# Reordering of expert steps, weight fetches and input turns around the last block's residual, feature transpose and first MLP layer

A Trainium2 kernel in Tile, reviewed for correctness before it was run.

## The reference

~~~python
import numpy as np
import jax
import jax.numpy as jnp
def _softmax(x, axis=-1):
    return jax.nn.softmax(x, axis=axis)
def _gelu(x):
    return jax.nn.gelu(x, approximate=True)
def _silu(x):
    return jax.nn.silu(x)
def _sigmoid(x):
    return jax.nn.sigmoid(x)
def _layernorm(x, axis=-1, eps=1e-5):
    m = jnp.mean(x, axis=axis, keepdims=True)
    v = jnp.var(x, axis=axis, keepdims=True)
    return (x - m) / jnp.sqrt(v + eps)
def _scatter_add(tgt, idx, src, axis=0):
    return tgt.at[idx].add(src)
def _segment_sum(src, seg, n):
    return jax.ops.segment_sum(src, seg, n)
kernel_name = 'mk_vit_tower_d1_tok_img256_e98e00'
def setup_inputs(seed: int = 0):
    np.random.seed(seed)
    _w = jnp.asarray
    def _rec_inputs():
        import jax
        import jax.numpy as jnp
        _rk = jax.random.key(seed)
        x = (-7.10856e-05 + 0.999911 * jax.random.normal(jax.random.fold_in(_rk, 1), (4, 64, 512, 64), jnp.float32))
        return x
    x = _rec_inputs()
    def _L0_tok_setup():
        import jax, jax.numpy as jnp
        import numpy as np
        PATCH_LEN = 16
        STRIDE = 8
        PAD = 8
        key = jax.random.key(seed)
        k1, k2 = jax.random.split(key)
        x = jax.random.normal(k1, (32, 64, 512, 64), dtype=jnp.float32)
        in_feat = 64 * (PATCH_LEN // 2 + 1) * 2
        W = jax.random.normal(k2, (256, in_feat), dtype=jnp.float32) * 0.02
        return {'x': x, 'W': W}
    _L0_tok_all = _L0_tok_setup()
    _L0_tok_in = {k: v for k, v in _L0_tok_all.items() if k in ('W', )}
    del _L0_tok_all
    def _L0_attn_setup():
        import jax, jax.numpy as jnp
        import numpy as np
        B, T, D = (8, 8192, 256)
        H = 4 * D
        def _layernorm(x, g, b, eps=1e-05):
            mu = jnp.mean(x, axis=-1, keepdims=True)
            var = jnp.var(x, axis=-1, keepdims=True)
            return (x - mu) / jnp.sqrt(var + eps) * g + b
        key = jax.random.key(seed)
        ks = jax.random.split(key, 16)
        s = 1.0 / np.sqrt(D)
        sh = 1.0 / np.sqrt(H)
        u = lambda k, shape, lim: jax.random.uniform(k, shape, jnp.float32, -lim, lim)
        return {'x': jax.random.normal(ks[0], (B, T, D), jnp.float32), 'Wq': u(ks[1], (D, D), s), 'bq': u(ks[2], (D,), s), 'Wk': u(ks[3], (D, D), s), 'bk': u(ks[4], (D,), s), 'Wv': u(ks[5], (D, D), s), 'bv': u(ks[6], (D,), s), 'decay': jnp.full((D,), 0.9, jnp.float32), 'ln1_g': jnp.ones((D,), jnp.float32), 'ln1_b': jnp.zeros((D,), jnp.float32), 'W1': u(ks[7], (H, D), s), 'b1': u(ks[8], (H,), s), 'W2': u(ks[9], (D, H), sh), 'b2': u(ks[10], (D,), sh), 'ln2_g': jnp.ones((D,), jnp.float32), 'ln2_b': jnp.zeros((D,), jnp.float32)}
    _L0_attn_all = _L0_attn_setup()
    _L0_attn_in = {k: v for k, v in _L0_attn_all.items() if k in ('Wq', 'bq', 'Wk', 'bk', 'Wv', 'bv', 'decay', 'ln1_g', 'ln1_b', 'W1', 'b1', 'W2', 'b2', 'ln2_g', 'ln2_b', )}
    del _L0_attn_all
    def _L0_ffn_setup():
        import jax, jax.numpy as jnp
        import numpy as np
        NUM_EXPERTS = 8
        TOP_K = 2
        B, S, D = (8, 8192, 256)
        def _moe(tokens, router_w, w1, b1, w2, b2):
            N = tokens.shape[0]
            E = router_w.shape[0]
            logits = tokens.astype(jnp.float32) @ router_w.astype(jnp.float32).T
            probs = jax.nn.softmax(logits, axis=-1)
            rw, re = jax.lax.top_k(probs, TOP_K)
            if TOP_K > 1:
                rw = rw / jnp.maximum(rw.sum(-1, keepdims=True), 1e-12)
            rw = rw.astype(tokens.dtype)
            combine = jnp.zeros((N, E), tokens.dtype).at[jnp.arange(N)[:, None], re].set(rw)
            out = tokens
            for e in range(E):
                h = jax.nn.gelu(tokens @ w1[e] + b1[e], approximate=False)
                y = h @ w2[e] + b2[e]
                out = out + combine[:, e:e + 1] * y
            return out
        key = jax.random.key(seed)
        ks = jax.random.split(key, 4)
        scale = 1.0 / np.sqrt(D).astype(np.float32)
        return {'input_embeddings': jax.random.normal(ks[0], (B, S, D), jnp.float32), 'router_w': jax.random.normal(ks[1], (NUM_EXPERTS, D), jnp.float32) * scale, 'w1': jax.random.normal(ks[2], (NUM_EXPERTS, D, D), jnp.float32) * scale, 'b1': jnp.zeros((NUM_EXPERTS, D), jnp.float32), 'w2': jax.random.normal(ks[3], (NUM_EXPERTS, D, D), jnp.float32) * scale, 'b2': jnp.zeros((NUM_EXPERTS, D), jnp.float32)}
    _L0_ffn_all = _L0_ffn_setup()
    _L0_ffn_in = {k: v for k, v in _L0_ffn_all.items() if k in ('router_w', 'w1', 'b1', 'w2', 'b2', )}
    del _L0_ffn_all
    return {
        "x": x,
        "L0_tok_W": _L0_tok_in["W"],
        "L0_attn_Wq": _L0_attn_in["Wq"],
        "L0_attn_bq": _L0_attn_in["bq"],
        "L0_attn_Wk": _L0_attn_in["Wk"],
        "L0_attn_bk": _L0_attn_in["bk"],
        "L0_attn_Wv": _L0_attn_in["Wv"],
        "L0_attn_bv": _L0_attn_in["bv"],
        "L0_attn_decay": _L0_attn_in["decay"],
        "L0_attn_ln1_g": _L0_attn_in["ln1_g"],
        "L0_attn_ln1_b": _L0_attn_in["ln1_b"],
        "L0_attn_W1": _L0_attn_in["W1"],
        "L0_attn_b1": _L0_attn_in["b1"],
        "L0_attn_W2": _L0_attn_in["W2"],
        "L0_attn_b2": _L0_attn_in["b2"],
        "L0_attn_ln2_g": _L0_attn_in["ln2_g"],
        "L0_attn_ln2_b": _L0_attn_in["ln2_b"],
        "L0_ffn_router_w": _L0_ffn_in["router_w"],
        "L0_ffn_w1": _L0_ffn_in["w1"],
        "L0_ffn_b1": _L0_ffn_in["b1"],
        "L0_ffn_w2": _L0_ffn_in["w2"],
        "L0_ffn_b2": _L0_ffn_in["b2"],
    }
def reference(x, L0_tok_W, L0_attn_Wq, L0_attn_bq, L0_attn_Wk, L0_attn_bk, L0_attn_Wv, L0_attn_bv, L0_attn_decay, L0_attn_ln1_g, L0_attn_ln1_b, L0_attn_W1, L0_attn_b1, L0_attn_W2, L0_attn_b2, L0_attn_ln2_g, L0_attn_ln2_b, L0_ffn_router_w, L0_ffn_w1, L0_ffn_b1, L0_ffn_w2, L0_ffn_b2):
    import jax
    import jax.numpy as jnp
    def _L0_tok_ref(x, W):
        import jax, jax.numpy as jnp
        import numpy as np
        PATCH_LEN = 16
        STRIDE = 8
        PAD = 8
        B, C, T, V = x.shape
        xp = jnp.pad(x, ((0, 0), (0, 0), (0, PAD), (0, 0)), mode='edge')
        Tp = T + PAD
        N = (Tp - PATCH_LEN) // STRIDE + 1
        idx = jnp.arange(N)[:, None] * STRIDE + jnp.arange(PATCH_LEN)[None, :]
        patches = xp[:, :, idx, :]
        patches = jnp.transpose(patches, (0, 4, 2, 3, 1))
        xf = jnp.fft.rfft(patches, axis=-2, norm='ortho')
        F = xf.shape[-2]
        x_real = xf.real.reshape(B, V, N, F * C)
        x_imag = xf.imag.reshape(B, V, N, F * C)
        x_emb = jnp.concatenate([x_real, x_imag], axis=-1)
        x_emb = x_emb @ W.T
        return x_emb.reshape(B, V * N, -1)
    def _L0_attn_ref(x, Wq, bq, Wk, bk, Wv, bv, decay, ln1_g, ln1_b, W1, b1, W2, b2, ln2_g, ln2_b):
        import jax, jax.numpy as jnp
        import numpy as np
        B, T, D = (8, 8192, 256)
        H = 4 * D
        def _layernorm(x, g, b, eps=1e-05):
            mu = jnp.mean(x, axis=-1, keepdims=True)
            var = jnp.var(x, axis=-1, keepdims=True)
            return (x - mu) / jnp.sqrt(var + eps) * g + b
        h = _layernorm(x, ln1_g, ln1_b)
        q = h @ Wq.T + bq
        k = h @ Wk.T + bk
        v = h @ Wv.T + bv
        kv = jnp.transpose(k * v, (1, 0, 2))
        qs = jnp.transpose(q, (1, 0, 2))
        def step(mem, inp):
            kv_t, q_t = inp
            mem = decay * mem + kv_t
            return (mem, q_t * mem)
        mem0 = jnp.zeros((x.shape[0], x.shape[2]), x.dtype)
        _, ret = jax.lax.scan(step, mem0, (kv, qs))
        x = x + jnp.transpose(ret, (1, 0, 2))
        h2 = _layernorm(x, ln2_g, ln2_b)
        mlp = jax.nn.relu(h2 @ W1.T + b1) @ W2.T + b2
        return x + mlp
    def _L0_ffn_ref(input_embeddings, router_w, w1, b1, w2, b2):
        import jax, jax.numpy as jnp
        import numpy as np
        NUM_EXPERTS = 8
        TOP_K = 2
        B, S, D = (8, 8192, 256)
        def _moe(tokens, router_w, w1, b1, w2, b2):
            N = tokens.shape[0]
            E = router_w.shape[0]
            logits = tokens.astype(jnp.float32) @ router_w.astype(jnp.float32).T
            probs = jax.nn.softmax(logits, axis=-1)
            rw, re = jax.lax.top_k(probs, TOP_K)
            if TOP_K > 1:
                rw = rw / jnp.maximum(rw.sum(-1, keepdims=True), 1e-12)
            rw = rw.astype(tokens.dtype)
            combine = jnp.zeros((N, E), tokens.dtype).at[jnp.arange(N)[:, None], re].set(rw)
            out = tokens
            for e in range(E):
                h = jax.nn.gelu(tokens @ w1[e] + b1[e], approximate=False)
                y = h @ w2[e] + b2[e]
                out = out + combine[:, e:e + 1] * y
            return out
        b, s, d = input_embeddings.shape
        tokens = input_embeddings.reshape(b * s, d)
        return _moe(tokens, router_w, w1, b1, w2, b2).reshape(b, s, d)
    h = _L0_tok_ref(x, L0_tok_W)
    h = h + _L0_attn_ref(_layernorm(h, axis=-1), L0_attn_Wq, L0_attn_bq, L0_attn_Wk, L0_attn_bk, L0_attn_Wv, L0_attn_bv, L0_attn_decay, L0_attn_ln1_g, L0_attn_ln1_b, L0_attn_W1, L0_attn_b1, L0_attn_W2, L0_attn_b2, L0_attn_ln2_g, L0_attn_ln2_b)
    h = h + _L0_ffn_ref(_layernorm(h, axis=-1), L0_ffn_router_w, L0_ffn_w1, L0_ffn_b1, L0_ffn_w2, L0_ffn_b2)
    return h
~~~

## The kernel before

This version read memory that it had not written, or went out of bounds:

~~~text
RuntimeError: Attempt to read data for sbuf tensor w_19202 (id: 2483) accessed memory that's potentially conflicting with
  - w_18420 (line 694, id: 2375)
~~~

Parts that the change does not touch are left out, as marked.

~~~python
from contextlib import ExitStack
from itertools import zip_longest
import numpy as np
import concourse.bass as bass
import concourse.tile as tile
from concourse import mybir
from concourse.bass import ts
from concourse.masks import make_identity
from concourse._compat import with_exitstack
F32 = mybir.dt.float32
I32 = mybir.dt.int32
U16 = mybir.dt.uint16
BF16 = mybir.dt.bfloat16
AF = mybir.ActivationFunctionType
ALU = mybir.AluOpType
AX = mybir.AxisListType
P = 128
PATCH, STRIDE = 16, 8
NF = PATCH // 2 + 1
EPS = 1e-5
TERMS = [
    list(range(0, NF, 2)) + [NF + f for f in range(2, NF - 1, 2)],
    list(range(1, NF, 2)) + [NF + f for f in range(1, NF - 1, 2)],
]
CH = len(TERMS[0]) // 2
# ... lines 26 to 42 left out
):
    nc = tc.nc
    B, NBLK, _, XW = x.shape
    D = wtok.shape[2]
    C = P // 2
    H = w1.shape[1]
    E = rw.shape[1]
    KD, KH = D // P, H // P
    J = STRIDE // 2
    TT = 4
    G = P // TT
    BLK = TT * P
    U = TT // 2
    NV = 8
    NQ = XW // (J * NV) // TT
    S = 2 * P
    NW = wex.shape[1]
    NB = B * NBLK
    NTOK = NB * BLK
    RW = D + 4
    FIRST, DIFF, SECOND, NUMBER = D, D + 1, D + 2, D + 3
    NS = NB - 1
    PERB = 2 * BLK // S
    FULL = [max(0, PERB * n - (E - 1)) for n in range(NS)]
    FULL.append(PERB * NS + E - 1)
    REG = NTOK + S
    ROWS = E * REG
    KMAX = FULL[NS] - FULL[NS - 1]
    const = ctx.enter_context(tc.tile_pool(name="const", bufs=1))
    early = ExitStack()
    emb = early.enter_context(tc.tile_pool(name="emb", bufs=1, side="right"))
    xpool = early.enter_context(tc.tile_pool(name="xp", bufs=1, side="right"))
    p_mm = ctx.enter_context(tc.tile_pool(name="p_mm", bufs=4, space=bass.MemoryType.PSUM))
    p_tm = ctx.enter_context(tc.tile_pool(name="p_tm", bufs=3, space=bass.MemoryType.PSUM))
    p_sm = ctx.enter_context(tc.tile_pool(name="p_sm", bufs=1, space=bass.MemoryType.PSUM))
    ident = const.tile([P, P], F32)
    make_identity(nc, ident)
    for _ in range(2):
        ps = p_mm.tile([P, TT, P], F32, name="mm")
        for t in range(TT):
            nc.tensor.transpose(ps[:, t, :], ident, ident)
    def load_x(i):
        xb = xpool.tile([P, XW], F32, name="xb")
        nc.sync.dma_start(out=xb, in_=x[i // NBLK, i % NBLK])
        return xb
    wu = emb.tile([P, 5, J, D], F32)
    with tc.tile_pool(name="prep", bufs=1) as prep:
        cf = prep.tile([P, J, 2 * CH * 2], F32)
        nc.sync.dma_start(out=cf, in_=coef)
        wf = prep.tile([P, 2, CH, D], F32)
# ... lines 93 to 96 left out
        same = prep.tile([P, C], F32)
        nc.vector.tensor_tensor(same, ident[:, :C], ident[:, C:], ALU.add)
        shape = [P, 2 * CH * 2, C]
        mix = prep.tile([P, J, 2 * CH * 2, C], F32)
# ... lines 101 to 107 left out
        for j in range(J):
            ps = p_mm.tile([P, 2, D], F32, name="mm")
# ... lines 110 to 124 left out
    vec = const.tile([P, vecs.shape[1]], F32)
    nc.sync.dma_start(out=vec, in_=vecs)
    wqkv_sb = const.tile([P, 3, KD, D], F32)
    nc.sync.dma_start(out=wqkv_sb, in_=wqkv.rearrange("w (k p) d -> p w k d", p=P))
    w1_sb = const.tile([P, KD, H], F32)
    nc.sync.dma_start(out=w1_sb, in_=w1.rearrange("(k p) h -> p k h", p=P))
    w2_sb = const.tile([P, KH, D], F32)
    nc.sync.dma_start(out=w2_sb, in_=w2.rearrange("(k p) d -> p k d", p=P))
    rw_sb = const.tile([P, KD, G], F32)
    nc.gpsimd.memset(rw_sb, 0.0)
    nc.sync.dma_start(out=rw_sb[:, :, :E], in_=rw.rearrange("(k p) e -> p k e", p=P))
    mb2_sb = const.tile([P, D], F32)
    nc.sync.dma_start(out=mb2_sb, in_=mb2.partition_broadcast(P))
    rc = const.tile([P, 2, P], BF16)
    with tc.tile_pool(name="marks", bufs=1) as marks:
        rc_f = marks.tile([P, 2, P], F32)
        nc.sync.dma_start(out=rc_f, in_=route_c)
        nc.gpsimd.tensor_copy(rc, rc_f)
    mhalf = const.tile([P, 2, TT], F32)
    nc.gpsimd.memset(mhalf, -0.5)
    key0 = const.tile([P, TT, E], F32)
    for e in range(E):
        nc.gpsimd.memset(key0[:, :, e : e + 1], float(E - e))
    tile_f = const.tile([P, KMAX], F32)
    nc.gpsimd.iota(tile_f, pattern=[[1, KMAX]], base=0, channel_multiplier=0, allow_small_or_imprecise_dtypes=True)
    ones_e = const.tile([P, E], F32)
    nc.gpsimd.memset(ones_e, 1.0)
    euler = const.tile([P, TT], F32)
    nc.gpsimd.memset(euler, float(np.e))
    first = const.tile([P, E + 1], F32)
    for e in range(E + 1):
        nc.gpsimd.memset(first[:, e : e + 1], float(e * REG + (S if e < E else 0)))
    ends = const.tile([P, E + 1], F32)
# ... lines 158 to 160 left out
    row_f = const.tile([P, 2], F32)
    nc.gpsimd.iota(row_f, pattern=[[P, 2]], base=0, channel_multiplier=1, allow_small_or_imprecise_dtypes=True)
    aside = const.tile([P, 2], F32)
    nc.gpsimd.iota(aside, pattern=[[P, 2]], base=NTOK, channel_multiplier=1, allow_small_or_imprecise_dtypes=True)
    taken = const.tile([P, E], F32)
    nc.gpsimd.memset(taken, 0.0)
    none = const.tile([P, 2, RW], F32)
# ... lines 168 to 171 left out
    dram = ctx.enter_context(tc.tile_pool(name="dram", bufs=1, space=bass.MemoryType.DRAM))
    one = ctx.enter_context(tc.tile_pool(name="one", bufs=1))
    two = ctx.enter_context(tc.tile_pool(name="two", bufs=2))
    three = ctx.enter_context(tc.tile_pool(name="three", bufs=3))
    four = ctx.enter_context(tc.tile_pool(name="four", bufs=4))
    six = ctx.enter_context(tc.tile_pool(name="six", bufs=6))
    five = ctx.enter_context(tc.tile_pool(name="five", bufs=5))
    twelve = ctx.enter_context(tc.tile_pool(name="twelve", bufs=12))
    small = ctx.enter_context(tc.tile_pool(name="small", bufs=2))
# ... lines 181 to 203 left out
    class Norm:
        def __init__(self):
            self.st = small.tile([P, TT, 6], F32, name="st")
            self.mv = small.tile([P, TT, 2], F32, name="mv")
# ... lines 208 to 210 left out
        def factors_here(self):
            self.rstd = small.tile([P, 1, TT], F32, name="rstd1")
# ... lines 213 to 221 left out
        def factors(self, twice=False):
            n = 2 if twice else 1
            self.rstd = small.tile([P, n, TT], F32, name=f"rstd{n}")
# ... lines 225 to 240 left out
    def to_features(dst, src):
        for k in range(KD):
            ps = p_mm.tile([P, BLK], F32, name="mm")
# ... lines 244 to 248 left out
    class Turn:
        def split(self, src):
            planes = one.tile([P, TT, 2 * D], U16, name="planes")
# ... lines 252 to 254 left out
        def start(self, planes):
            self.turned = one.tile([P, TT, 2, KD, P], U16, name="turned")
            n = TT // len(planes)
            for j, plane in enumerate(planes):
                to = self.turned[:, j * n : (j + 1) * n]
                nc.sync.dma_start(out=to.rearrange("p t i k q -> p (t i k) q"), in_=plane, transpose=True)
        def join(self, dst, copy):
            for k in range(KD):
# ... lines 263 to 265 left out
    def feature_mm(w, rhs, m):
        ps = p_mm.tile([P, BLK], F32, name="mm")
# ... lines 268 to 272 left out
    carry = const.tile([P, KD], F32)
    EARLY = 6
    class Block:
        def __init__(self, i):
            self.i = i
        def differences(self, xb):
# ... lines 279 to 284 left out
            self.xv = emb.tile([P, 5, w, NQ], F32, name="xv")
# ... lines 286 to 301 left out
        def embed(self):
            xv = self.xv.rearrange("p i (j w) n -> p i j (w n)", j=J)
            self.h = three.tile([P, TT, D], F32, name="h")
            h = [self.h[:, t, :] for t in range(TT)]
            def products(which):
                ps = p_tm.tile([P, 2, D], F32, name="tm")
# ... lines 308 to 315 left out
            ab = emb.tile([P, 2, D], F32, name="ab")
# ... lines 317 to 334 left out
            norm.stats(self.h, TT - 1)
            norm.factors(twice=True)
            yield
            self.z = one.tile([P, TT, D], F32, name="z")
            self.zz = one.tile([P, TT, D], F32, name="zz")
            norm.apply(self.zz, self.h, 1)
            norm.apply(self.z, self.h, 0)
        def split1(self):
            if self.i < EARLY:
                return
            self.turn = Turn()
            self.turn.split(self.zz)
        def features1(self):
            self.hT = two.tile([P, KD, BLK], F32, name="hT")
            if self.i < EARLY or self.i == NS:
                to_features(self.hT, self.zz)
                return
            self.turn.join(self.hT, nc.vector.tensor_copy)
        def retention(self, m):
            if m == 0:
                self.kv = one.tile([P, KD, BLK], F32, name="kv")
                self.ret = one.tile([P, KD, BLK], F32, name="ret")
            ks = two.tile([P, BLK], F32, name="ks")
            at = slice(m, m + 1)
            def tiles_order(a):
                return a.rearrange("p (r w) -> p w r", r=TT)
# ... lines 361 to 373 left out
            nc.vector.tensor_tensor_scan(
                ks,
                vec[:, DEC + m : DEC + m + 1].to_broadcast([P, BLK]),
                self.kv[:, m, :],
                0.0 if self.i % NBLK == 0 else carry[:, at],
                ALU.mult,
                ALU.add,
            )
            nc.vector.tensor_copy(carry[:, at], ks[:, BLK - 1 : BLK])
            pq = feature_mm(wqkv_sb[:, 0], self.hT, m)
            nc.vector.scalar_tensor_tensor(
# ... lines 385 to 391 left out
        def residual(self):
            norm = Norm()
            for u in range(U):
                ps = p_tm.tile([P, 2, D], F32, name="tm")
# ... lines 396 to 404 left out
            self.zz = one.tile([P, TT, D], F32, name="zz")
# ... lines 406 to 409 left out
        def split2(self):
            if self.i < EARLY:
                return
            self.turn = Turn()
            self.turn.split(self.zz)
        def features2(self):
            self.hT = two.tile([P, KD, BLK], F32, name="hT")
            if self.i < EARLY or self.i == NS:
                to_features(self.hT, self.zz)
                return
            self.turn.join(self.hT, nc.scalar.copy)
        def mlp_in(self, m):
            if m == 0:
                self.aT = one.tile([P, KH, BLK], F32, name="aT")
            ps = feature_mm(w1_sb, self.hT, m)
            nc.scalar.activation(self.aT[:, m, :], ps, AF.Relu, bias=vec[:, MB1 + m : MB1 + m + 1])
        def mlp_out(self, u, between=None):
            if u == 0:
                self.norm = Norm()
            ps = p_tm.tile([P, 2, D], F32, name="tm")
# ... lines 430 to 443 left out
            if u == U - 1:
                self.norm.factors_here() if self.i >= NS - 1 else self.norm.factors()
                self.tok = one.tile([P, TT, D], F32, name="tok")
# ... lines 447 to 451 left out
                self.by = small.tile([P, 2, TT], F32, name="by")
                nc.vector.tensor_scalar(self.by[:, 0, :], rstd, 1.0, None, ALU.add)
                nc.vector.scalar_tensor_tensor(self.by[:, 1, :], mean, -1.0, rstd, ALU.mult, ALU.mult)
        def store(self):
# ... lines 456 to 464 left out
            self.stored = nc.sync.dma_start(out=rows_of(self.i), in_=self.h)
            unordered("sums", self.stored, ())
        def rows(self):
            self.row = two.tile([P, TT, RW], I32, name="row")
# ... lines 469 to 476 left out
        def turn3(self):
            self.turn = Turn()
            self.turn.start([self.row.bitcast(U16)[:, t, : 2 * D] for t in range(TT)])
        def join3(self):
            self.tokT = one.tile([P, KD, BLK], F32, name="tokT")
            self.turn.join(self.tokT, nc.vector.tensor_copy)
        def features3(self):
            self.tokT = one.tile([P, KD, BLK], F32, name="tokT")
            to_features(self.tokT, self.tok)
        def logits(self):
            self.lg = p_sm.tile([P, TT, G], F32, name="sm")
# ... lines 488 to 498 left out
        def choose(self):
# ... lines 500 to 503 left out
            lg = small.tile(shape, F32, name="lg")
            top = small.tile([P, TT], F32, name="top")
            if self.i == NS:
                first_key = small.tile([P, TT], F32, name="first_key")
            else:
                first_key = self.row.bitcast(F32)[:, :, FIRST]
            turned = small.tile([P, TT, G], F32, name="turned_lg")
# ... lines 511 to 513 left out
            key = small.tile(shape, F32, name="key")
            self.oh = oh = small.tile([P, 2, TT, E], F32, name="oh")
# ... lines 516 to 519 left out
            second = small.tile([P, TT], F32, name="second")
# ... lines 521 to 526 left out
            self.both = small.tile(shape, dtype, name=f"both_{dtype.name}")
            nc.vector.tensor_tensor(self.both, oh[:, 0], oh[:, 1], ALU.add)
            self.ex = small.tile([P, TT], F32, name="ex")
            nc.gpsimd.tensor_tensor(self.ex, euler, second, ALU.pow)
        def weights(self, diff, second):
            share = small.tile([P, TT], F32, name="share")
# ... lines 533 to 536 left out
        def combine(self):
            diff = small.tile([P, TT], F32, name="diff")
            second = small.tile([P, TT], F32, name="second")
# ... lines 540 to 546 left out
        def place(self, at_once=True):
            oh = self.oh
            ps = p_sm.tile([P, 2, TT, E], F32, name="sm")
            for i in range(2):
                nc.tensor.matmul(ps[:, i], lhsT=rc[:, i, :], rhs=self.both, start=True, stop=True)
            before = small.tile([P, TT, E], F32, name="before")
            nc.vector.tensor_copy(before[:, 0, :], cnt)
# ... lines 554 to 558 left out
            to = small.tile([P, 2, TT], I32, name="to")
            rowf = small.tile([P, 2, TT], F32, name="rowf")
# ... lines 561 to 567 left out
        def scatter(self, upto, anchor=None):
# ... lines 569 to 582 left out
            if upto == TT and self.i == 0:
# ... lines 584 to 590 left out
                )
                unordered("sums", write, ())
    def after(what, others):
        for other in others:
            tc.add_manual_dep(
# ... lines 596 to 604 left out
    xbuf = dram.tile([ROWS, RW], I32, name="xbuf")
    def take(n, block, writes):
# ... lines 607 to 609 left out
        full = small.tile([P, E], F32, name="full")
# ... lines 611 to 613 left out
        whole = small.tile([P, E], I32, name="whole")
# ... lines 615 to 618 left out
        upto = small.tile([P, E + 1], F32, name="upto")
        nc.vector.memset(upto[:, 0:1], 0.0)
        nc.vector.tensor_tensor_scan(upto[:, 1:], ones_e, full, 0.0, ALU.mult, ALU.add)
        base = small.tile([P, E + 1], F32, name="base")
# ... lines 623 to 626 left out
        past = small.tile([P, KMAX, E], F32, name="past")[:, :k, :]
# ... lines 628 to 633 left out
        def along(to, of):
            step = small.tile([P, E], F32, name="step")
            nc.vector.tensor_tensor(step, of[:, 1:], of[:, :E], ALU.subtract)
            steps = one.tile([P, KMAX, E], F32, name="steps")[:, :k, :]
            nc.vector.tensor_tensor(steps, past, step.unsqueeze(1).to_broadcast(shape), ALU.mult)
            nc.vector.tensor_reduce(to, steps, AX.X, ALU.add)
        expert = small.tile([P, KMAX], F32, name="expert")[:, :k]
        nc.vector.tensor_reduce(expert, past, AX.X, ALU.add)
        table = four.tile([P, 2, KMAX], I32, name="table")[:, :, :k]
        if block.i >= NS - 1:
            nc.vector.tensor_scalar(table[:, 0, :], expert, float(E - 1), None, ALU.min)
        else:
            nc.vector.tensor_scalar(table[:, 0, :], expert, float(P), float((E - 1) * P), ALU.mult, ALU.min)
        row = small.tile([P, KMAX], F32, name="from_row")[:, :k]
        along(row, base)
        nc.vector.scalar_tensor_tensor(row, tile_f[:, :k], float(S), row, ALU.mult, ALU.add)
        done = None
        if n < NS:
            nc.vector.tensor_scalar(table[:, 1, :], row, base[:, 0:1], None, ALU.add)
            nc.vector.tensor_scalar(upto, upto, float(k), None, ALU.min)
            nc.vector.tensor_tensor(taken, taken, upto[:, 1:], ALU.add)
            nc.vector.tensor_tensor(taken, taken, upto[:, :E], ALU.subtract)
        else:
            end = small.tile([P, KMAX], F32, name="end")[:, :k]
            along(end, ends)
            nc.vector.tensor_scalar(row, row, base[:, 0:1], float(S), ALU.add, ALU.add)
            nc.vector.scalar_tensor_tensor(end, end, cnt[:, 0:1], row, ALU.add, ALU.min)
            nc.vector.tensor_scalar(table[:, 1, :], end, float(-S), None, ALU.add)
            nc.vector.tensor_tensor(row, row, end, ALU.subtract)
            shape = [P, k, 2]
            before = one.tile([P, KMAX, 2], F32, name="earlier")[:, :k, :]
            nc.vector.tensor_tensor(
                before,
                row.unsqueeze(2).to_broadcast(shape),
                row_f.unsqueeze(1).to_broadcast(shape),
                ALU.is_gt,
            )
            done = one.tile([P, KMAX, 2], I32, name="done")[:, :k, :]
            nc.vector.tensor_tensor(done, before, aside.unsqueeze(1).to_broadcast(shape), ALU.mult)
        for t in range(k):
            tiles.append(Tile(table[0:1], t, block, writes if t == 0 else [], done))
    bank, loaded = [], []
    def load_bank():
        early.close()
        late = ctx.enter_context(tc.tile_pool(name="late", bufs=1, side="right"))
        bank.append(late.tile([P, E, NW], F32, name="bank"))
        for e in range(E):
            nc.scalar.dma_start(out=bank[0][:, e, :], in_=wex[ts(e, P), :])
            loaded.append(e)
            yield
    AHEAD = 4
    last_product = [None]
    tiles = []
    added = []
    class Tile:
        def __init__(self, table, t, block, writes, done):
            self.table, self.t, self.block, self.writes = table, t, block, writes
            self.done = done
        def load(self):
            t = self.t
            self.w = five.tile([P, NW], F32, name="w")
            if self.block.i < NS - 1:
                wrow = nc.sync.value_load(self.table[:, 0, t : t + 1], min_val=0, max_val=(E - 1) * P)
                nc.sync.dma_start(out=self.w, in_=wex[bass.ds(wrow, P), :])
            def rows():
                row = nc.sync.value_load(self.table[:, 1, t : t + 1], min_val=0, max_val=ROWS - S)
                return xbuf[bass.ds(row, S), :]
            self.xh = six.tile([P, 2 * KD, S], U16, name="xh")
            read = nc.sync.dma_start(out=self.xh, in_=rows().bitcast(U16)[:, : 2 * D], transpose=True)
            unordered("rows", read, self.writes)
            self.xg = twelve.tile([P, 2, RW - D], I32, name="xg")
            read = nc.sync.dma_start(out=self.xg, in_=rows()[:, D:].rearrange("(c p) d -> p c d", p=P))
            unordered("rows", read, self.writes)
        def there(self):
            return self.block.put == TT
        def fetch(self):
            if self.block.i >= NS - 1:
                assert len(loaded) == E
                t = self.t
                engine, copy = ((nc.vector, nc.vector.tensor_copy), (nc.scalar, nc.scalar.copy))[t % 2]
                e = engine.value_load(self.table[:, 0, t : t + 1], min_val=0, max_val=E - 1)
                copy(self.w.unsqueeze(1), bank[0][:, bass.ds(e, 1), :])
        def turn(self):
            self.xT = two.tile([P, KD, S], F32, name="xT")
            halves = self.xT.rearrange("p k s -> p (k s)").bitcast(U16).rearrange("p (k s i) -> p k s i", k=KD, i=2)
            for i in range(2):
                nc.scalar.copy(halves[:, :, :, 1 - i], self.xh[:, i * KD : (i + 1) * KD, :])
        def enter(self):
            self.ge = two.tile([P, KD, S], F32, name="ge")
            ps = p_mm.tile([P, KD, S], F32, name="mm")
            for m in range(KD):
                for k in range(KD):
                    nc.tensor.matmul(
                        ps[:, m, :],
                        lhsT=self.w[:, k * D + m * P : k * D + (m + 1) * P],
                        rhs=self.xT[:, k, :],
                        start=k == 0,
                        stop=k == KD - 1,
                    )
            for m in range(KD):
                nc.scalar.activation(
                    self.ge[:, m, :], ps[:, m, :], AF.Gelu, bias=self.w[:, 5 * D + m : 5 * D + m + 1]
                )
        def leave(self):
            w = self.w
            self.ps = ps = p_tm.tile([P, 2, D], F32, name="tm")
            for c in range(2):
                for k in range(KD):
                    last_product[0] = nc.tensor.matmul(
                        ps[:, c, :],
                        lhsT=self.ge[:, k, ts(c, P)],
                        rhs=w[:, (2 + k) * D : (3 + k) * D],
                        start=k == 0,
                        stop=k == KD - 1,
                    )
        def sums(self):
            w, ps = self.w, self.ps
            share = small.tile([P, 2], F32, name="tile_share")
            tag = w[:, 5 * D + KD : 5 * D + KD + 1]
            nc.vector.scalar_tensor_tensor(
                share, self.xg.bitcast(F32)[:, :, FIRST - D], tag, self.xg.bitcast(F32)[:, :, DIFF - D], ALU.is_equal, ALU.mult
            )
            nc.vector.tensor_tensor(share, share, self.xg.bitcast(F32)[:, :, SECOND - D], ALU.add)
            y = four.tile([P, 2, D], F32, name="y")
            nc.vector.tensor_tensor(y, ps, w[:, 4 * D : 5 * D].unsqueeze(1).to_broadcast([P, 2, D]), ALU.add)
            for c in range(2):
                nc.vector.tensor_scalar(y[:, c, :], y[:, c, :], share[:, c : c + 1], None, ALU.mult)
            number = self.xg[:, :, NUMBER - D : NUMBER - D + 1]
            if self.done is not None:
                known = small.tile([P, 2, 1], I32, name="known")
                nc.vector.tensor_tensor(known[:, :, 0], number[:, :, 0], self.done[:, self.t, :], ALU.max)
                number = known
            before = added[-2:] + [self.block.stored]
            for c in range(2):
                add = nc.gpsimd.indirect_dma_start(
                    out=out,
                    out_offset=bass.IndirectOffsetOnAxis(ap=number[:, c, :], axis=0),
                    in_=y[:, c, :],
                    in_offset=None,
                    compute_op=ALU.add,
                )
                unordered("sums", add, before)
                added.append(add)
    class Expert:
        def __init__(self, e, block):
            self.e, self.block = e, block
        def there(self):
            return True
        def load(self):
            self.w = bank[0][:, self.e, :]
        def fetch(self):
            pass
        def turn(self):
            pass
        def enter(self):
            self.ge = one.tile([P, KD, BLK], F32, name=("kv", "ret")[self.e % 2])
            for m in range(KD):
                ps = p_mm.tile([P, BLK], F32, name="mm")
                for k in range(KD):
                    nc.tensor.matmul(
                        ps,
                        lhsT=self.w[:, k * D + m * P : k * D + (m + 1) * P],
                        rhs=self.block.tokT[:, k, :],
                        start=k == 0,
                        stop=k == KD - 1,
                    )
                nc.scalar.activation(
                    self.ge[:, m, :], ps, AF.Gelu, bias=self.w[:, 5 * D + m : 5 * D + m + 1]
                )
        def leave(self):
            w, h = self.w, self.block.h
            for u in range(U):
                ps = p_tm.tile([P, 2, D], F32, name="tm")
                for i in range(2):
                    for k in range(KD):
                        nc.tensor.matmul(
                            ps[:, i, :],
                            lhsT=self.ge[:, k, ts(2 * u + i, P)],
                            rhs=w[:, (2 + k) * D : (3 + k) * D],
                            start=k == 0,
                            stop=k == KD - 1,
                        )
                y = one.tile([P, U, D], F32, name="zz")
                nc.vector.tensor_tensor(
                    y, ps, w[:, 4 * D : 5 * D].unsqueeze(1).to_broadcast([P, 2, D]), ALU.add
                )
                for i in range(2):
                    t = 2 * u + i
                    share = self.block.share[:, t, self.e : self.e + 1]
                    nc.vector.scalar_tensor_tensor(h[:, t, :], y[:, i, :], share, h[:, t, :], ALU.mult, ALU.add)
                if self.e == E - 1:
                    queue = nc.sync if u else nc.scalar
                    store = queue.dma_start(
                        out=rows_of(self.block.i)[:, ts(u, 2), :], in_=h[:, ts(u, 2), :]
                    )
                    unordered("sums", store, ())
        def sums(self):
            pass
    at = dict(load=0, fetch=0, turn=0, enter=0, leave=0, sums=0)
    def advance(what, upto):
        while at[what] < min(upto, len(tiles)):
            if what == "load" and not tiles[at[what]].there():
                break
            getattr(tiles[at[what]], what)()
            at[what] += 1
    def expert_halves(fetch=True, sums=True, load=True):
        n = at["enter"]
        if load:
            advance("load", n + AHEAD)
        assert at["load"] >= min(n + 2, len(tiles))
        advance("turn", n + 2)
        advance("enter", n + 1)
        yield
        advance("leave", n)
        if sums:
            advance("sums", n)
        if fetch:
            advance("fetch", n + AHEAD)
    def run(steps):
        for _ in steps:
            pass
    def expert_step(**how):
        run(expert_halves(**how))
    blocks = [Block(i) for i in range(NB)]
    LEFT = 3
    def slot(known, load=True):
        if len(tiles) - at["enter"] > LEFT and at["enter"] + 2 <= known:
            expert_step(load=load)
    MANUAL = {
        mybir.EngineType.SP,
        mybir.EngineType.PE,
        mybir.EngineType.DVE,
        mybir.EngineType.Activation,
    }
    with tc.manual_schedule(engines=MANUAL):
        for _ in blocks[0].differences(xs.pop(0)):
            pass
        xs[1] = load_x(1)
        for i in range(NS):
            new = blocks[i]
            known = len(tiles)
            mid = blocks[i - 1] if i >= 1 else None
            old = blocks[i - 2] if i >= 2 else None
            embed = new.embed()
            next(embed)
            if at["enter"] == 0:
                advance("turn", 2)
            if i > 1:
                mid.features2()
            if old:
                old.rows()
                old.turn3()
            next(embed)
            if i == 1:
                mid.features2()
            next(embed)
            if mid:
                mid.sum_up()
            if i == 0:
                for w, g, b, to, name in ((wqkv_sb, G1, B1, BQ, "tok"), (w1_sb.unsqueeze(1), G2, B2, MB1, "tokT")):
                    shape = [P, KD, BLK] if name == "tokT" else [P, TT, D]
                    room = one.tile(shape, F32, name=name).rearrange("p a b -> p (a b)")
                    fold(w, g, b, to, room, p_tm.tile([P, 2, D], F32, name="tm"))
            next(embed, None)
            slot(known, load=False)
            if old:
                old.join3()
            for m in range(KH):
                if mid:
                    mid.mlp_in(m)
                if m == 1:
                    new.split1()
                    if at["enter"]:
                        advance("load", at["enter"] + AHEAD - 1)
                if m == TT - 1:
                    slot(known)
                if m == KH // 2 and old:
                    old.store()
                if m == KH - 3:
                    ahead = blocks[i + 1].differences(xs.pop(i + 1))
                    next(ahead)
                    new.features1()
                    next(ahead)
            if i == NS - 1:
                slot(known)
            if old:
                old.logits()
            for m in range(KD):
                new.retention(m)
                if old and m == 0:
                    old.choose()
            if old:
                take(old.i + 1, old, old.place(at_once=False))
                old.scatter(1)
            if i + 2 < NB:
                xs[i + 2] = load_x(i + 2)
            slot(known)
            if old:
                old.scatter(2, last_product[0])
            if mid:
                mid.mlp_out(0)
            if old:
                old.scatter(3, last_product[0])
            new.residual()
            slot(known, load=False)
            if old:
                old.scatter(4, last_product[0])
            if at["enter"] == 0:
                advance("load", 2)
            if i:
                new.split2()
            if at["enter"]:
                advance("load", at["enter"] + AHEAD - 1)
            if mid:
                mid.mlp_out(1)
        last, mid, old = blocks[NS], blocks[NS - 1], blocks[NS - 2]
        embed = last.embed()
        next(embed)
        mid.features2()
        old.rows()
        old.turn3()
        old.store()
        next(embed)
        next(embed)
        mid.sum_up()
        next(embed, None)
        expert_step()
        weights = load_bank()
        old.join3()
        for m in range(KH):
            mid.mlp_in(m)
            if m in (1, 3, 5, 7):
                next(weights)
            if m == TT - 1:
                expert_step()
            if m == KH - 3:
                last.features1()
        next(weights)
        old.logits()
        old.choose()
        expert_step()
        writes = old.place()
        next(weights)
        last.retention(0)
        mid.mlp_out(0)
        next(weights)
        take(NS - 1, old, writes)
        next(weights)
        mid.mlp_out(1)
        last.retention(1)
        beside = expert_halves(fetch=False)
        next(beside)
        mid.features3()
        mid.rows()
        advance("leave", at["enter"] - 1)
        mid.logits()
        mid.choose()
        run(beside)
        expert_step(fetch=False, sums=False)
        writes = mid.place()
        advance("sums", at["leave"])
        last.residual()
        expert_step(fetch=False, sums=False)
        expert_step(fetch=False, sums=False)
        advance("sums", at["leave"])
        expert_step(fetch=False)
        take(NS, mid, writes)
        expert_step(fetch=False)
        last.features2()
        mid.store()
        last.sum_up()
        for m in range(KH):
            last.mlp_in(m)
            if m == TT - 1:
                expert_step()
        expert_step()
        last.mlp_out(0, expert_step)
        expert_step()
        last.mlp_out(1, expert_step)
        rest = tiles[at["load"] :]
        del tiles[at["load"] :]
        for e in range(E):
            tiles.extend(rest[len(rest) * e // (E - 1) : len(rest) * (e + 1) // (E - 1)])
            tiles.append(Expert(e, last))
        expert_step()
        expert_step()
        last.features3()
        last.logits()
        last.choose()
        last.combine()
        while at["sums"] < len(tiles):
            expert_step()
def _dft():
    t = np.arange(STRIDE)[:, None]
    f = np.arange(NF)[None, :]
    a = 2 * np.pi * ((t * f) % PATCH) / PATCH
    full = np.concatenate([np.cos(a), -np.sin(a)], axis=1) / np.sqrt(PATCH)
    full = full[:, np.concatenate(TERMS)].reshape(2, STRIDE // 2, 2, CH, 2)
    full = full.transpose(4, 1, 2, 3, 0).reshape(2, STRIDE // 2, -1)
    return np.ascontiguousarray(np.repeat(full, P // 2, axis=0).astype(np.float32))
def _terms(w):
    w = w.T.reshape(2 * NF, P // 2, -1)[np.concatenate(TERMS)]
    return w.reshape(2 * CH, P, -1).transpose(1, 0, 2)
def _experts(w1, w2, b1, b2):
    E, D, _ = w1.shape
    parts = [w.reshape(E, -1, P, D).transpose(0, 2, 1, 3).reshape(E, P, -1) for w in (w1, w2)]
    tag = np.repeat(np.arange(E, 0, -1, dtype=np.float32)[:, None, None], P, axis=1)
    parts += [np.repeat(b2[:, None, :], P, axis=1), b1.reshape(E, -1, P).transpose(0, 2, 1), tag]
    return np.concatenate(parts, axis=2).reshape(E * P, -1)
def _segments(x):
    B, C, T, V = x.shape
    x = np.concatenate([x, np.repeat(x[:, :, -1:], STRIDE, axis=2)], axis=2)
    x = x.reshape(B, C, T // STRIDE + 1, 2, STRIDE // 2, V // 8, 8).transpose(0, 5, 3, 1, 4, 6, 2)
    parts = [x[..., r::4] for r in range(4)]
    parts = [p.reshape(B, V // 8, 2 * C, -1) for p in parts]
    return np.concatenate(parts, axis=3)
def kernel(**inputs):
    import concourse.bacc as bacc
    from concourse.bass_utils import run_bass_kernel_spmd
    a = {k.removeprefix("L0_"): np.asarray(v) for k, v in inputs.items()}
    def columns(v):
        return v.reshape(-1, P).T
    vecs = [
        columns(a[n])
        for n in (
            "attn_bq",
            "attn_bk",
            "attn_bv",
            "attn_decay",
            "attn_ln1_g",
            "attn_ln1_b",
            "attn_ln2_g",
            "attn_ln2_b",
            "attn_b1",
            "ffn_b1",
        )
    ]
    given = {
        "x": _segments(a["x"]),
        "coef": _dft(),
        "wtok": _terms(a["tok_W"]),
        "wqkv": np.stack([a["attn_Wq"].T, a["attn_Wk"].T, a["attn_Wv"].T]),
        "vecs": np.concatenate(vecs, axis=1),
        "w1": a["attn_W1"].T,
        "w2": a["attn_W2"].T,
        "mb2": a["attn_b2"],
        "rw": a["ffn_router_w"].T,
        "wex": _experts(a["ffn_w1"], a["ffn_w2"], a["ffn_b1"], a["ffn_b2"]),
        "route_c": np.stack([np.triu(np.ones((P, P)), 1), np.ones((P, P))], axis=1).astype(np.float32),
    }
    B, C, T, V = a["x"].shape
    nc = bacc.Bacc("TRN2", target_bir_lowering=False, num_devices=1, dynamic_dma_scratch_size=8192)
    arrays, args = {}, []
    for name, v in given.items():
        arrays[f"in_{name}"] = np.ascontiguousarray(v)
        args.append(nc.dram_tensor(f"in_{name}", v.shape, F32, kind="ExternalInput").ap())
    n, D = B * V * (T // STRIDE), a["tok_W"].shape[0]
    shape = (n + 256, D)
    args.append(nc.dram_tensor("out_0", shape, F32, kind="ExternalOutput").ap())
    with tile.TileContext(nc) as tc:
        vit_tower_kernel(tc, *args)
    r = run_bass_kernel_spmd(nc, [arrays], core_ids=[0])
    return np.asarray(r.results[0]["out_0"])[:n].reshape(B, -1, D)
~~~

## The change

The tail of the kernel interleaves the remaining expert tiles with the last block's retention, residual and MLP, so that the tensor engine stays busy while the other engines finish. One expert step moves ahead of `last.residual()`. The step after `take(NS, mid, writes)` now follows `last.features2()` and fetches weights from the resident bank for the tiles just created. A new `turn` argument keeps the next tile's plane copies out of that step, and they are issued inside the MLP loop after `m == 1` instead.

~~~diff
--- before.py
+++ after.py
@@ -835,14 +835,14 @@
             if what == "load" and not tiles[at[what]].there():
                 break
             getattr(tiles[at[what]], what)()
             at[what] += 1
-    def expert_halves(fetch=True, sums=True, load=True):
+    def expert_halves(fetch=True, sums=True, load=True, turn=True):
         n = at["enter"]
         if load:
             advance("load", n + AHEAD)
         assert at["load"] >= min(n + 2, len(tiles))
-        advance("turn", n + 2)
+        advance("turn", n + 1 + turn)
         advance("enter", n + 1)
         yield
         advance("leave", n)
         if sums:
@@ -991,20 +991,22 @@
         run(beside)
         expert_step(fetch=False, sums=False)
         writes = mid.place()
         advance("sums", at["leave"])
+        expert_step(fetch=False, sums=False)
         last.residual()
-        expert_step(fetch=False, sums=False)
         expert_step(fetch=False, sums=False)
         advance("sums", at["leave"])
         expert_step(fetch=False)
         take(NS, mid, writes)
-        expert_step(fetch=False)
         last.features2()
+        expert_step(turn=False)
         mid.store()
         last.sum_up()
         for m in range(KH):
             last.mlp_in(m)
+            if m == 1:
+                advance("turn", at["enter"] + 1)
             if m == TT - 1:
                 expert_step()
         expert_step()
         last.mlp_out(0, expert_step)
~~~

## The check

The check is the build for the chip, then a run in the instruction-level simulator with its race detector on. The run must end, and the outputs must be finite and agree with the reference within bounds. The ways it can end:

A. it passes
B. a data race: two accesses to the same memory (SBUF, PSUM or DRAM) that nothing orders, a PSUM bank conflict among them
C. a semaphore race: a wait that different increments can meet, or an increment or clear that is not ordered with a wait and can change what the wait sees
D. deadlock or hang: instructions wait on each other for ever, whether the build finds the cycle, the simulator stops, or the run times out
E. NaN or inf turns up in an output or on the way
F. wrong values: finite, but they differ from the reference by more than the check allows
G. a read of memory that was never written or still holds another tile's data, or an access out of bounds
H. the build refuses the kernel: no space, an operand or instruction that the hardware rules do not allow, or a check of the builder such as low-precision accumulation
I. the chip stops the program with an error

## The review, before the run

**Sizes.** B=4 and NBLK=8 give NB=32 and NS=31. FULL[29]=109, FULL[30]=113 and FULL[31]=131. Tiles 0..112 belong to blocks up to 29 and get `w` by DMA in `load`. Tiles 113..130 belong to block 30, and their `w` is first written in `fetch`.

**Main loop.** In steady state the four `slot` calls advance `enter` by four per trip. The loop ends with enter=104, turn=105, leave=sums=103, load=107 and fetch=107.

**Old fault.**
- Three full tail steps (n=104, 105, 106) bring fetch to 109. Every later step up to n=112 had `fetch=False`.
- The step at n=113 then ran `enter` on tile 113 before its own `fetch`, so the matmul read a `w` slot that still held an earlier tile. This matches the message.

**New trace.**

| step | load | turn | enter | leave | sums | fetch |
|---|---|---|---|---|---|---|
| beside, n=107 | 111 | 109 | 108 | 107 | 107 | 109 |
| n=108, then place and sums | 112 | 110 | 109 | 108 | 108 | 109 |
| n=109, then residual | 113 | 111 | 110 | 109 | 108 | 109 |
| n=110, then sums | 113 | 112 | 111 | 110 | 110 | 109 |
| n=111, then take(NS) | 113 | 113 | 112 | 111 | 111 | 109 |
| n=112, `turn=False` | 116 | 113 | 113 | 112 | 112 | 116 |
| m==1 turn | 116 | 114 | 113 | 112 | 112 | 116 |
| n=113 | 117 | 115 | 114 | 113 | 113 | 117 |

Tile 113 is fetched at n=112, turned at m==1 and entered at n=113. Later steps fetch to n+4 and enter n+1, so no late tile is read before it is written. From n=113 on, the other counters equal those of the earlier version.

**Bank ready.** `next(weights)` runs eight times before `take(NS, ...)`: four in the loop, then four singles. `assert len(loaded) == E` therefore holds at n=112.

**`w`, five slots.** At the n=112 fetch, `sums` has covered tiles up to 111. Tile 112 plus 113, 114 and 115 make four live. The earlier peak, tiles 108..112 at n=109, is exactly five. Each reused slot's last reader is earlier in code order.

**`xT` and `ge`, two slots each.** Tile 112's `xT` was made at n=111, so `turn=False` starves nothing. Tile 113 reuses the slot of 111, already entered. `ge` for 112 reuses that of 110, whose `leave` ran at n=111.

**`xh` and `xg`.** Three `xh` tiles wait at n=112 against six slots. `xg` tiles 111..115 make five against twelve.

**PSUM `tm`, three slots.** This is the place that deserves the least trust. At n=109 `leave` fills tile 108's `ps` with `sums=False`. `residual` then uses two `tm` tiles, and n=110 writes tile 109's `ps` before `sums` of 108. The peak is three. Tile 109 needs a slot freed by `residual`, not 108's. Slots come from a free pool and `residual` consumes its own tiles, so PE waits only for earlier readers. Strict rotation would deadlock here, but a free pool does not.

**`features2` ahead of the step.** For i == NS it uses `to_features`, with `mm` slots copied out at once. `hT` has two slots, and both older users (mid's MLP, last's retention) are finished. `zz` is written by `residual` before it.

**Stores and adds.** `sums` at n=112 reaches only tile 111, whose block already has `stored`. Tile 113's `sums` comes at n=114, after `mid.store()`. The chain `added[-2:] + [self.block.stored]` keeps its order.

**xbuf.** `mid.place()` still falls between the same two loads, and the first late read still carries `writes`.

**Engine order in `fetch`.** Tiles 113 and 115 are copied on DVE and 114 on ACT. ACT depends only on the table, the bank and earlier slots, so no cycle forms.

**Experts appended later.** Load is 121 if each `mlp_out` calls `between` once. Expert 0 then sits at index 122, after `features3` and `combine`.

**Numerics and space.** No new tile, dtype or arithmetic appears. Elided helpers leave some residual doubt.

Chances: A 77%, B 5%, C 1%, D 7%, E 1%, F 3%, G 4%, H 1%, I 1%.

Forecast: A

## The result

The version passed the check.

## Why

The earlier version's failure is printed, and the counters account for it.

**Fetch before enter.** PERB is 4 and E is 8, so FULL[30] is 113 and FULL[31] is 131. The 18 tiles 113..130 belong to block NS - 1. For them `load` writes no `w`, because of `if self.block.i < NS - 1:`, and the first write is the copy in `fetch`.

Before the change, every step from n=107 to n=112 passed `fetch=False`. The step at n=113 ran `advance("enter", n + 1)`, hence tile 113's matmuls, before its own `advance("fetch", n + AHEAD)`. A read of a `w` without its own first write fits the error, which names two `w` tiles; the message does not number the tile.

After the change, n=112 is `expert_step(turn=False)`, with fetch left on. It stands after `take(NS, mid, writes)`, so tiles 113, 114 and 115 exist and get their weights there. Tile 113 is entered at n=113. From then on fetch reaches n + 4 and enter n + 1. By the counters, putting `fetch=False` back on that step would again enter tile 113 before its fetch (not run).

**Bank.** Eight `next(weights)` calls, four in the MLP loop and four single ones, precede that fetch. `assert len(loaded) == E` therefore holds.

**`w`, five slots.** At n=109 tiles 108 to 112 are live, exactly five. Tile 112's DMA can reuse a slot because `advance("sums", at["leave"])` after `mid.place()` has already read tile 107's weights for the last time. With that line after the moved step, a sixth `w` would have been wanted while 107 was unread by `sums`. What follows from that is not run. At the n=112 fetch only 112 and the three new tiles are live.

**Turns.** `advance("turn", n + 1 + turn)` reaches 113 at n=112, where turn already stands. Tile 112 was turned at n=111, so its `enter` finds its `xT`. Tile 113 is turned at `m == 1` and can take the slot of 111, entered at n=111. Without the call at `m == 1`, n=113 would still turn 113 and 114 before entering 113, so by the counters that call sets timing only (not run).

**`tm` banks, three slots.** Code order is: `leave` of tile 108, two tiles in `residual`, `leave` of 109, then `sums` of 108 and 109. The possible waiter, the PE write for 109, stands after residual's tiles and before `sums` of 108, which holds 108's bank. If 109 gets a slot that `residual` freed, it waits only for earlier readers. If it got 108's slot, PE would wait for a later DVE instruction. No printed line makes that `sums` wait for 109's matmuls.

**`last.features2()` before the step.** `zz` comes from `last.residual()`, and no printed line between writes it. The new `hT` needs a slot whose readers, mid's MLP or last's retention, are already behind in code.

**Adds into `out`.** At n=112 `sums` stops at tile 111 and at n=113 at tile 112. Tile 113's `sums`, which needs `self.block.stored` of mid, comes at n=114, after `mid.store()`.

Not settled: the bodies of `residual`, `to_features`, `unordered` and `scatter` are left out, and no run isolates the individual moves.

## On a chip

The pass does not show that the accumulating writes into `out` keep every addend on a chip: the Trainium skill's "DMA: Bandwidth & Descriptors" says that an accumulate holds nothing between its read and its write, and that a repeated index in one DMA keeps one addend. The code leans on `before = added[-2:] + [self.block.stored]` and on helper lines left out above; no chip run is shown.

## The review in hindsight

The deciding step was right: the review ran all the `at` counters through the tail, found that tile 113 was entered before its fetch in the old order, and showed "Tile 113 is fetched at n=112, turned at m==1 and entered at n=113." It then checked the slots where the moved step could have cost something.

Two statements were weaker than they look. "Strict rotation would deadlock here" was not worked out. The PE write for 109 precedes `sums` of 108 in code order, but they run on different engines, and no printed line makes that DVE work wait for 109's matmuls. A delay is all that the printed code supports.

"The four `slot` calls" holds for the steady state, but the last trip has a fifth, under `if i == NS - 1:`, which the review does not mention. That trip begins with known=105 and enter=100. The two earlier slots bring enter to 102, so `len(tiles) - at["enter"] > LEFT` compares 3 with 3 and the extra call does nothing. The figure 104 stands, but the call had to be ruled out.

## What to carry to other kernels

When a software pipeline keeps separate counters for load, fetch, turn, enter and leave, and steps may skip some of them, tabulate every counter through the epilogue and check each producer against its consumer at every step. Look hardest where the producer changes, as here where `w` passes from a DMA in `load` to a copy in `fetch`: a fetch skipped there let a step reach its weights before they were written. When a step moves across other work, recount the live tiles of each tag against its slots, and check that the last reader of each reused slot comes earlier in code.
